# Start-up rework: QKV bias split prepared ahead of the rest, a separate signal to the first projection, and expert-weight loads issued during the first blocks

A Trainium2 kernel in raw Bass, reviewed for correctness before it was run.

## The reference

~~~python
import numpy as np
import jax
import jax.numpy as jnp
def _softmax(x, axis=-1):
    return jax.nn.softmax(x, axis=axis)
def _gelu(x):
    return jax.nn.gelu(x, approximate=True)
def _silu(x):
    return jax.nn.silu(x)
def _sigmoid(x):
    return jax.nn.sigmoid(x)
def _layernorm(x, axis=-1, eps=1e-05):
    m = jnp.mean(x, axis=axis, keepdims=True)
    v = jnp.var(x, axis=axis, keepdims=True)
    return (x - m) / jnp.sqrt(v + eps)
def _scatter_add(tgt, idx, src, axis=0):
    return tgt.at[idx].add(src)
def _segment_sum(src, seg, n):
    return jax.ops.segment_sum(src, seg, n)
kernel_name = 'mk_seq_preln_d1_jaxref_r4_48b1ac'
def setup_inputs(seed: int=0):
    np.random.seed(seed)
    _w = jnp.asarray
    def _L0_attn_setup():
        import jax, jax.numpy as jnp
        import numpy as np
        B, N, D, H = (4, 1024, 256, 16)
        HD = D // H
        MLP = 4 * D
        def _ln(x, w, b):
            m = x.mean(-1, keepdims=True)
            v = x.var(-1, keepdims=True)
            return (x - m) / jnp.sqrt(v + 1e-05) * w + b
        key = jax.random.key(seed)
        ks = jax.random.split(key, 12)
        s = 1.0 / np.sqrt(D)
        sm = 1.0 / np.sqrt(MLP)
        return {'q_x': jax.random.normal(ks[0], (B, N, D), jnp.float32), 'ln1_w': jnp.ones((D,), jnp.float32), 'ln1_b': jnp.zeros((D,), jnp.float32), 'wq': jax.random.normal(ks[1], (D, D), jnp.float32) * s, 'bq': jnp.zeros((D,), jnp.float32), 'wk': jax.random.normal(ks[2], (D, D), jnp.float32) * s, 'bk': jnp.zeros((D,), jnp.float32), 'wv': jax.random.normal(ks[3], (D, D), jnp.float32) * s, 'bv': jnp.zeros((D,), jnp.float32), 'wo': jax.random.normal(ks[4], (D, D), jnp.float32) * s, 'bo': jnp.zeros((D,), jnp.float32), 'ln2_w': jnp.ones((D,), jnp.float32), 'ln2_b': jnp.zeros((D,), jnp.float32), 'fc_w': jax.random.normal(ks[5], (D, MLP), jnp.float32) * s, 'fc_b': jnp.zeros((MLP,), jnp.float32), 'proj_w': jax.random.normal(ks[6], (MLP, D), jnp.float32) * sm, 'proj_b': jnp.zeros((D,), jnp.float32)}
    _L0_attn_in = _L0_attn_setup()
    def _L0_ffn_setup():
        import jax, jax.numpy as jnp
        import numpy as np
        B, T, D = (4, 1024, 256)
        E = 8
        TOP_K = 2
        FFN = 768
        HALF = FFN // 2
        def _kaiming_uniform(key, shape, fan_in):
            bound = 1.0 / np.sqrt(fan_in)
            return jax.random.uniform(key, shape, jnp.float32, -bound, bound)
        key = jax.random.key(seed)
        ks = jax.random.split(key, 7)
        x = jax.random.normal(ks[0], (B, T, D), jnp.float32)
        gate_w = _kaiming_uniform(ks[1], (E, D), D) * 0.01
        w_up = _kaiming_uniform(ks[2], (E, FFN, D), D)
        w_down = _kaiming_uniform(ks[3], (E, D, HALF), HALF)
        sg_gate = _kaiming_uniform(ks[4], (HALF, D), D)
        sg_up = _kaiming_uniform(ks[5], (HALF, D), D)
        sg_down = _kaiming_uniform(ks[6], (D, HALF), HALF)
        return {'x': x, 'gate_w': gate_w, 'w_up': w_up, 'w_down': w_down, 'sg_gate': sg_gate, 'sg_up': sg_up, 'sg_down': sg_down}
    _L0_ffn_in = _L0_ffn_setup()
    _d = {'L0_attn_q_x': _L0_attn_in['q_x'], 'L0_attn_ln1_w': _L0_attn_in['ln1_w'], 'L0_attn_ln1_b': _L0_attn_in['ln1_b'], 'L0_attn_wq': _L0_attn_in['wq'], 'L0_attn_bq': _L0_attn_in['bq'], 'L0_attn_wk': _L0_attn_in['wk'], 'L0_attn_bk': _L0_attn_in['bk'], 'L0_attn_wv': _L0_attn_in['wv'], 'L0_attn_bv': _L0_attn_in['bv'], 'L0_attn_wo': _L0_attn_in['wo'], 'L0_attn_bo': _L0_attn_in['bo'], 'L0_attn_ln2_w': _L0_attn_in['ln2_w'], 'L0_attn_ln2_b': _L0_attn_in['ln2_b'], 'L0_attn_fc_w': _L0_attn_in['fc_w'], 'L0_attn_fc_b': _L0_attn_in['fc_b'], 'L0_attn_proj_w': _L0_attn_in['proj_w'], 'L0_attn_proj_b': _L0_attn_in['proj_b'], 'L0_ffn_gate_w': _L0_ffn_in['gate_w'], 'L0_ffn_w_up': _L0_ffn_in['w_up'], 'L0_ffn_w_down': _L0_ffn_in['w_down'], 'L0_ffn_sg_gate': _L0_ffn_in['sg_gate'], 'L0_ffn_sg_up': _L0_ffn_in['sg_up'], 'L0_ffn_sg_down': _L0_ffn_in['sg_down']}
    _x0 = _d['L0_attn_q_x']
    _d['L0_attn_q_x'] = jax.random.normal(jax.random.fold_in(jax.random.key(seed), 1), (16, 512, 256), dtype=_x0.dtype)
    del _x0
    return _d
def reference(L0_attn_q_x, L0_attn_ln1_w, L0_attn_ln1_b, L0_attn_wq, L0_attn_bq, L0_attn_wk, L0_attn_bk, L0_attn_wv, L0_attn_bv, L0_attn_wo, L0_attn_bo, L0_attn_ln2_w, L0_attn_ln2_b, L0_attn_fc_w, L0_attn_fc_b, L0_attn_proj_w, L0_attn_proj_b, L0_ffn_gate_w, L0_ffn_w_up, L0_ffn_w_down, L0_ffn_sg_gate, L0_ffn_sg_up, L0_ffn_sg_down):
    def _L0_attn_ref(q_x, ln1_w, ln1_b, wq, bq, wk, bk, wv, bv, wo, bo, ln2_w, ln2_b, fc_w, fc_b, proj_w, proj_b):
        import jax, jax.numpy as jnp
        import numpy as np
        B, N, D, H = (4, 1024, 256, 16)
        HD = D // H
        MLP = 4 * D
        def _ln(x, w, b):
            m = x.mean(-1, keepdims=True)
            v = x.var(-1, keepdims=True)
            return (x - m) / jnp.sqrt(v + 1e-05) * w + b
        b, n, c = q_x.shape
        xn = _ln(q_x, ln1_w, ln1_b)
        q = (xn @ wq + bq).reshape(b, n, H, HD).transpose(0, 2, 1, 3)
        k = (xn @ wk + bk).reshape(b, n, H, HD).transpose(0, 2, 1, 3)
        v = (xn @ wv + bv).reshape(b, n, H, HD).transpose(0, 2, 1, 3)
        fq = jax.nn.elu(q) + 1.0
        fk = jax.nn.elu(k) + 1.0
        kv = jnp.einsum('bhnd,bhne->bnde', fk, v)
        qkv = jnp.einsum('bhnd,bnde->bhne', fq, kv)
        k_sum = fk.sum(axis=1)
        qk = jnp.einsum('bhnd,bnd->bhn', fq, k_sum)
        attn = qkv / (qk[..., None] + 1e-06)
        attn = attn.transpose(0, 2, 1, 3).reshape(b, n, c)
        attn = attn @ wo + bo
        x = q_x + attn
        h = _ln(x, ln2_w, ln2_b)
        h = jax.nn.gelu(h @ fc_w + fc_b, approximate=False)
        return x + (h @ proj_w + proj_b)
    def _L0_ffn_ref(x, gate_w, w_up, w_down, sg_gate, sg_up, sg_down):
        import jax, jax.numpy as jnp
        import numpy as np
        B, T, D = (4, 1024, 256)
        E = 8
        TOP_K = 2
        FFN = 768
        HALF = FFN // 2
        def _kaiming_uniform(key, shape, fan_in):
            bound = 1.0 / np.sqrt(fan_in)
            return jax.random.uniform(key, shape, jnp.float32, -bound, bound)
        b, t, d = x.shape
        xf = x.reshape(b * t, d)
        N = xf.shape[0]
        logits = xf @ gate_w.T
        topk_logits, topk_idx = jax.lax.top_k(logits, TOP_K)
        topk_w = jax.nn.softmax(topk_logits.astype(jnp.float32), axis=-1).astype(x.dtype)
        comb = jnp.zeros((N, E), x.dtype).at[jnp.arange(N)[:, None], topk_idx].add(topk_w)
        wg = w_up[:, :HALF, :]
        wu = w_up[:, HALF:, :]
        out = jnp.zeros_like(xf)
        for e in range(E):
            g = xf @ wg[e].T
            u = xf @ wu[e].T
            y = jax.nn.silu(g) * u @ w_down[e].T
            out = out + comb[:, e:e + 1] * y
        shared = jax.nn.silu(xf @ sg_gate.T) * (xf @ sg_up.T) @ sg_down.T
        return (shared + out).reshape(b, t, d)
    x = L0_attn_q_x
    x = x + _L0_attn_ref(_layernorm(x, axis=-1), L0_attn_ln1_w, L0_attn_ln1_b, L0_attn_wq, L0_attn_bq, L0_attn_wk, L0_attn_bk, L0_attn_wv, L0_attn_bv, L0_attn_wo, L0_attn_bo, L0_attn_ln2_w, L0_attn_ln2_b, L0_attn_fc_w, L0_attn_fc_b, L0_attn_proj_w, L0_attn_proj_b)
    x = x + _L0_ffn_ref(_layernorm(x, axis=-1), L0_ffn_gate_w, L0_ffn_w_up, L0_ffn_w_down, L0_ffn_sg_gate, L0_ffn_sg_up, L0_ffn_sg_down)
    return x
_drawn_inputs = setup_inputs
def setup_inputs(seed=0):
    import zlib
    import numpy as np
    out = dict(_drawn_inputs(seed))
    spreads = {'L0_attn_ln1_w': (1.0, 0.2),
     'L0_attn_ln1_b': (0.0, 0.652),
     'L0_attn_bq': (0.0, 0.8),
     'L0_attn_bk': (0.0, 0.8),
     'L0_attn_bv': (0.0, 0.565),
     'L0_attn_bo': (0.0, 0.1),
     'L0_attn_ln2_w': (1.0, 0.2),
     'L0_attn_ln2_b': (0.0, 0.1),
     'L0_attn_fc_b': (0.0, 0.1),
     'L0_attn_proj_b': (0.0, 0.1)}
    factors = {'L0_attn_wq': 3.189}
    for name, (base, spread) in spreads.items():
        noise = np.random.default_rng([zlib.crc32(name.encode()), seed]).standard_normal(out[name].shape)
        drawn = base * np.exp(spread * noise) if base else spread * noise
        out[name] = jnp.asarray(drawn.astype(out[name].dtype))
    for name, factor in factors.items():
        out[name] = (out[name] * factor).astype(out[name].dtype)
    return out
~~~

## The kernel before

This version passed the check below.

Parts that the change does not touch are left out, as marked.

~~~python
from contextlib import ExitStack
import concourse.bass as bass
from concourse import mybir
FP32 = mybir.dt.float32
BF16 = mybir.dt.bfloat16
INT32 = mybir.dt.int32
UINT32 = mybir.dt.uint32
ALU = mybir.AluOpType
ACT = mybir.ActivationFunctionType
AX = mybir.AxisListType
P = 128
TOKENS = 16 * 512
D = 256
KC = D // P
HEADS = 16
HD = D // HEADS
MLP = 4 * D
FCH = MLP // P
EXPERTS = 8
HALF = 384
HCH = HALF // P
TPB = 4
BLOCK = TPB * P
BLOCKS = TOKENS // BLOCK
EPS = 1e-5
REGION = TOKENS + P
SORTED_TILES = 2 * TOKENS // P + EXPERTS
SPARE_TILES = EXPERTS
ROW = D + 4
C_TOK, C_W0, C_W1, C_E0 = D, D + 1, D + 2, D + 3
EXW = KC * 2 * HALF + HCH * D
POOL_TILE = 3
POOL_HEADS = 4
DVE_HEADS = HEADS - POOL_HEADS
ORDER = (POOL_TILE, 0, 1, 2)
POOL_STEPS, DVE_STEPS = 23, 82
HE = HD + 1
def build(nc, x, wqkv, b_tok, ln1w, ln1b, ln2w, ln2b, wo, fc_w, fc_b, proj_w, gate_w, sg_up, sg_down,
          experts, out):
    ctx = ExitStack()
    with ctx:
        def sb(name, shape, dt=FP32):
            return ctx.enter_context(nc.sbuf_tensor(name, shape, dt))
        def sem(name):
            return ctx.enter_context(nc.semaphore(name))
        x_blk = x.rearrange("(b t p) d -> b p t d", t=TPB, p=P)
        out_blk = out[0:TOKENS, :].rearrange("(b t p) d -> b p t d", t=TPB, p=P)
        rows_sorted = nc.dram_tensor("rows_sorted", [EXPERTS * REGION + SPARE_TILES * P, ROW], FP32,
# ... lines 49 to 55 left out
        sgdn_sb = sb("sgdn_sb", [P, HCH, D])
        exp_sb = sb("exp_sb", [P, EXPERTS, EXW])
        ln_sb = sb("ln_sb", [P, 4, KC])
        fcb_sb = sb("fcb_sb", [P, FCH])
        ones_bf = sb("ones_bf", [P, P], BF16)
        before_bf = sb("before_bf", [P, P], BF16)
        bias_bf = sb("bias_bf", [P, 5 * D], BF16)
        ident = sb("ident", [P, P])
        xin = sb("xin", [P, TPB, D])
# ... lines 65 to 70 left out
        fqk_pool = sb("fqk_pool", [P, 2, HEADS, HD])
        prod = sb("prod", [P, HEADS * HE * HD])
        prod_pool = sb("prod_pool", [P, HEADS * HE * HD])
        qkv = [sb(f"qkv{j}", [P, HEADS, HE]) for j in range(2)]
# ... lines 75 to 114 left out
        tok_i = [sb(f"tok_i{j}", [P, 1], INT32) for j in range(2)]
        xg = [prod[:, j * ROW:(j + 1) * ROW] for j in range(2)]
        xgT = [prod[:, 1024 + j * D:1024 + (j + 1) * D] for j in range(2)]
        hg = prod[:, 2048:2048 + HALF]
        hact = prod[:, 2560:2560 + HALF]
        hgT = [prod[:, 3072 + j * HALF:3072 + (j + 1) * HALF] for j in range(2)]
        tab_e, tab_ei, tab_row = (prod[:, 3840 + i * SORTED_TILES:3840 + (i + 1) * SORTED_TILES]
                                  for i in range(3))
        tab_ei, tab_row = tab_ei.bitcast(INT32), tab_row.bitcast(INT32)
        w_row = [prod[:, 4280 + j:4281 + j] for j in range(2)]
        w_tmp = prod[:, 4288:4290]
        meta = prod[:, 4296:4300]
        tiles_f, tiles_to, cnt_i = (prod[:, 4248 + i * EXPERTS:4248 + (i + 1) * EXPERTS] for i in range(3))
        cnt_i = cnt_i.bitcast(INT32)
        tab_first = prod_pool[:, 0:SORTED_TILES]
        iota_k = prod_pool[:, 1024:1024 + SORTED_TILES]
        bias_hi = prod_pool[:, 0:5 * D // 2].bitcast(BF16)
        yg = [prod_pool[:, j * D:(j + 1) * D] for j in range(2)]
        def bank(name):
            return ctx.enter_context(nc.psum_tensor(name, [P, 512], FP32))
        p_xT, p_q0, p_q1, p_core, p_b0, p_b1, p_b2, p_b3 = (
            bank(n) for n in ("p_xT", "p_q0", "p_q1", "p_core", "p_b0", "p_b1", "p_b2", "p_b3"))
        shared_bank = (p_b0, p_b2, p_b3)
        LOGITS, RANKS = 0, 2 * TPB * EXPERTS
        gate_bank, up_bank, y_bank = (p_q0, p_b0), (p_q1, p_b1), (p_b2, p_b3)
        weights_in = [sem(f"weights_in{j}") for j in range(3)]
        experts_in = sem("experts_in")
        pool_const = sem("pool_const")
        const_ready = sem("const_ready")
        tmp_ready = sem("tmp_ready")
        xin_loaded = sem("xin_loaded")
        ln1_var = sem("ln1_var")
        ln1_std = sem("ln1_std")
        ln1_scale = sem("ln1_scale")
        xhat_ready = sem("xhat_ready")
        scale_ready = sem("scale_ready")
        xT_psum = sem("xT_psum")
        xnT_ready = sem("xnT_ready")
        qkv_psum = sem("qkv_psum")
        qkv_taken = sem("qkv_taken")
        feat_ready = sem("feat_ready")
        pool_v_used = sem("pool_v_used")
        pool_qkv = sem("pool_qkv")
        share_ready = sem("share_ready")
        share_done = sem("share_done")
        attn_ready = sem("attn_ready")
        attnT_psum = sem("attnT_psum")
        attnT_ready = sem("attnT_ready")
        xres_loaded = sem("xres_loaded")
        a_ready = sem("a_ready")
        wo_psum = sem("wo_psum")
        ln2_var = sem("ln2_var")
# ... lines 167 to 216 left out
        def wait(eng, s, value):
            if not isinstance(value, int) or value > 0:
                eng.wait_ge(s, value)
        def stand_alone(eng):
            eng.sem_inc(waits_passed, 1)
        class Chain:
# ... lines 223 to 236 left out
                self.before, self.per_round = self.base + self.n, per_round
                self.base, self.n = self.before + done * per_round, 0
            def leave(self, rounds):
                assert self.n == self.per_round, f"{self.n} steps in a round"
                self.base, self.n = self.before + rounds * self.per_round, 0
        def announce(eng, ins, s, value):
            ins.then_inc(s, 1)
            eng.wait_ge(s, value)
        FIRST, LAST = 3, BLOCKS
        block = ctx.enter_context(nc.Block())
        @block.sync
        def _(sp):
            sp.dma_start(xin[:], x_blk[0]).then_inc(xin_loaded, 16)
            for dst, src in ((wqkv_sb, wqkv), (ln_sb[:, 0, :], ln1w), (ln_sb[:, 1, :], ln1b),
                             (ln_sb[:, 2, :], ln2w), (ln_sb[:, 3, :], ln2b), (fcb_sb, fc_b)):
                sp.dma_start(dst[:] if dst in (wqkv_sb, fcb_sb) else dst, src).then_inc(weights_in[0], 16)
            sp.dma_start(prod[:, 0:5 * D], b_tok.to_broadcast([P, 5 * D])).then_inc(weights_in[0], 16)
            for dst, src in ((wo_sb, wo), (fc_sb, fc_w), (proj_sb, proj_w)):
                sp.dma_start(dst[:], src).then_inc(weights_in[1], 16)
            for dst, src in ((gate_sb, gate_w), (sgup_sb, sg_up), (sgdn_sb, sg_down)):
                sp.dma_start(dst[:], src).then_inc(weights_in[2], 16)
            for e in range(EXPERTS):
                sp.dma_start(exp_sb[:, e, :], experts[e]).then_inc(experts_in, 16)
            sp.wait_ge(const_ready, 1)
            sp.dma_start(rows_sorted[EXPERTS * REGION:, :].rearrange("(j p) d -> p j d", p=P),
                         pad_row[:].unsqueeze(1).to_broadcast([P, SPARE_TILES, ROW])
                         ).then_inc(init_stored, 16)
            sp.dma_start(out[TOKENS:TOKENS + P, :], pad_row[:, 0:D]).then_inc(init_stored, 16)
            def body(c, core, stage_b, tail):
                if stage_b:
                    wait(sp, x1_read, c - 1)
                    sp.dma_start(xres[:], x_blk[bass.ds(c - 1, 1)].rearrange("b p t d -> p (b t) d")
                                 ).then_inc(xres_loaded, 16)
                if core and (not isinstance(c, int) or c < BLOCKS - 1):
                    wait(sp, xT_psum, 4 * (c + 1))
                    sp.dma_start(xin[:], x_blk[bass.ds(c + 1, 1)].rearrange("b p t d -> p (b t) d")
                                 ).then_inc(xin_loaded, 16)
                if tail:
                    wait(sp, out_ready, c - 1)
                    sp.dma_start(out_blk[bass.ds(c - 2, 1)].rearrange("b p t d -> p (b t) d"), x1[:]
                                 ).then_inc(out_stored, 16)
            for c in range(FIRST):
                body(c, True, c >= 1, c >= 2)
            with sp.Fori(FIRST, LAST - 1) as c:
                body(c, True, True, True)
            body(BLOCKS - 1, True, True, True)
            body(BLOCKS, False, True, True)
            body(BLOCKS + 1, False, False, True)
            sp.wait_ge(tables_ready, 1)
            sp.wait_ge(init_stored, 32)
            sp.wait_ge(pads_stored, 16 * EXPERTS)
            sp.wait_ge(scattered, 16 * 2 * TPB * BLOCKS)
            def load(k, j):
                row = sp.value_load(tab_row[0:1, bass.ds(k, 1)], min_val=0,
                                    max_val=EXPERTS * REGION + (SPARE_TILES - 1) * P)
                wait(sp, gT_psum, k - 1)
                wait(sp, xg_meta, k - 1)
                sp.dma_start(xg[j], rows_sorted[bass.ds(row, P), :]).then_inc(xg_loaded[j], 16)
            load(0, 0)
            load(1, 1)
            with sp.Fori(1, SORTED_TILES // 2) as m:
                load(2 * m, 0)
                load(2 * m + 1, 1)
            sp.wait_ge(out_stored, 16 * BLOCKS)
            sp.wait_ge(added, 16 * SORTED_TILES)
        @block.gpsimd
        def _(pool):
# ... lines 304 to 330 left out
            def heads(c, u):
# ... lines 332 to 334 left out
                done(g.tensor_tensor(
# ... lines 336 to 339 left out
                    .to_broadcast([P, HD, POOL_HEADS, HE]), ALU.mult))
                announce(pool, halve(qkv[u % 2][:, DVE_HEADS:, :].rearrange("p h e -> p (h e)"), at),
                         share_done, 3 * c + u)
            def scatter(c):
# ... lines 344 to 357 left out
            def gate_shared(c):
                wait(pool, up_taken, 2 * HCH * (c - 1))
                announce(pool, g.tensor_tensor(sg_g, sg_g, sg_u, ALU.mult), shared_h, c - 1)
            def body(c, core, stage_b, tail):
                if tail:
                    gate_shared(c)
                    scatter(c)
                if core:
# ... lines 366 to 371 left out
                    heads(c, 1)
                    announce(pool, halve(kv_pool[:].rearrange("p d e -> p (d e)"), first=4), pool_v_used, c + 1)
                if stage_b:
                    wait(pool, xres_loaded, 16 * c)
                    wait(pool, ln2_var, c)
                    announce(pool, g.tensor_tensor(xres[:], xres[:], xmid[:], ALU.add), xsum_ready, c)
                if core:
                    heads(c, 2)
                    done(g.tensor_tensor(
# ... lines 381 to 383 left out
                        kv_pool[:].unsqueeze(2).to_broadcast([P, HD, HEADS, HE]), ALU.mult))
                    announce(pool, halve(qkv_pool[:].rearrange("p h e -> p (h e)")), pool_qkv, c + 1)
                    heads(c, 3)
            for c in range(FIRST):
# ... lines 388 to 416 left out
        def _(act):
# ... lines 418 to 426 left out
            def take_qkv(c, u):
                n = 4 * c + u
                wait(act, qkv_psum, n + 1)
                wait(act, feat_ready, n)
                a.activation(eqk[:], p_q0[:], ACT.Exp)
                a.activation(rqk[:], p_q0[:], ACT.Relu)
                v = p_q1[:, 0:D].rearrange("p (h e) -> p h e", h=HEADS)
                if u == 0:
                    wait(act, pool_v_used, c)
                    ins = a.activation(v_pool[:, :, 0:HD], v, ACT.Copy)
                else:
                    ins = a.activation(v_dve[u % 2][:].rearrange("p e h -> p h e"), v, ACT.Copy)
                ins.then_inc(qkv_taken, 1)
# ... lines 440 to 446 left out
            def take_pair(c, banks, psum, ready):
                for k, bnk in enumerate(banks):
                    wait(act, psum, KC * (c - 1) + k + 1)
                    a.activation(bT[:, k, :], bnk[:], ACT.Copy).then_inc(ready, 1)
            def take_shared(c, parts):
                for n in parts:
                    wait(act, up_psum, 2 * HCH * (c - 1) + n + 1)
                    dst, func = ((sg_g, ACT.Silu), (sg_u, ACT.Copy))[n % 2]
# ... lines 455 to 457 left out
            def body(c, core, stage_b, tail):
                more = core and (not isinstance(c, int) or c < BLOCKS - 1)
                if core:
                    take_x(c, 2)
# ... lines 462 to 565 left out
        def _(dve):
# ... lines 567 to 599 left out
            def features(c, u):
# ... lines 601 to 605 left out
                else:
                    done.later(v.scalar_tensor_tensor(fq[u % 2][:].rearrange("p h d -> p (h d)"), eqk[:, 0:D], 1.0,
                                                      rqk[:, 0:D], ALU.min, ALU.add))
                    ins = v.scalar_tensor_tensor(
                        fkT, eqk[:, D:2 * D].rearrange("p (h d) -> p d h", h=HEADS), 1.0,
                        rqk[:, D:2 * D].rearrange("p (h d) -> p d h", h=HEADS), ALU.min, ALU.add)
                announce(dve, ins, feat_ready, n + 1)
            fkT = p_core[:, 0:D].rearrange("p (d h) -> p d h", d=HD)
            kv_first = 512 - HE * HD
            kvT = p_core[:, kv_first:512].rearrange("p (e d) -> p e d", e=HE)
            def kv_products(u):
                done.later(v.tensor_reduce(kvT[:, HD, :], fkT, AX.X, ALU.add))
                done.later(v.tensor_tensor(
                    prod[:, 0:HD * HD * HEADS].rearrange("p (e d h) -> p e d h", e=HD, d=HD),
                    fkT.unsqueeze(1).to_broadcast([P, HD, HD, HEADS]),
                    v_dve[u % 2][:].unsqueeze(2).to_broadcast([P, HD, HD, HEADS]), ALU.mult))
            def kv_sums(half):
                n = HD * HD // 2
                done.later(v.tensor_reduce(
                    p_core[:, kv_first + half * n:kv_first + (half + 1) * n],
                    prod[:, half * n * HEADS:(half + 1) * n * HEADS].rearrange("p (a h) -> p a h", h=HEADS),
                    AX.X, ALU.add))
            def share(c, u):
                done.sync()
                announce(dve, v.tensor_copy(kvT_pool[:], kvT), share_ready, 3 * c + u)
            def q_products(u):
                done.sync()
                done.later(v.tensor_tensor(
                    prod[:, 0:DVE_HEADS * HE * HD].rearrange("p (h e d) -> p h e d", h=DVE_HEADS, e=HE),
                    fq[u % 2][:, 0:DVE_HEADS].unsqueeze(2).to_broadcast([P, DVE_HEADS, HE, HD]),
                    kvT.unsqueeze(1).to_broadcast([P, DVE_HEADS, HE, HD]), ALU.mult))
            def q_sums(u):
                done.sync()
                done.later(v.tensor_reduce(
                    qkv[u % 2][:, 0:DVE_HEADS].rearrange("p h e -> p (h e)"),
                    prod[:, 0:DVE_HEADS * HE * HD].rearrange("p (a d) -> p a d", d=HD), AX.X, ALU.add))
            def divide_1(src):
                return done.later(v.tensor_scalar(den[:], src[:, :, HD], 1e-6, None, ALU.add))
# ... lines 644 to 661 left out
            def residual_1(c):
                wait(dve, a_ready, TPB * c)
                wait(dve, wo_psum, c)
                flat = xmid[:].rearrange("p t d -> p (t d)")
                for k, bnk in enumerate((p_b2, p_b3)):
                    done.later(v.tensor_tensor(flat[:, 512 * k:512 * k + 512],
                                               flat[:, 512 * k:512 * k + 512], bnk[:], ALU.add))
                done.sync()
                stats(lambda t: xmid[:, t, :], mv_b)
                announce(dve, v.tensor_scalar(sq_b[:], mv_b[:, :, 1], 1.0, EPS, ALU.mult, ALU.add),
                         ln2_var, c)
            def residual_2(c):
                wait(dve, xsum_ready, c)
                wait(dve, out_stored, 16 * (c - 1))
                flat, res = (z[:].rearrange("p t d -> p (t d)") for z in (x1, xres))
                for k, bnk in enumerate((p_b0, p_b1)):
                    wait(dve, proj_psum, 2 * (c - 1) + k + 1)
                    done(v.tensor_tensor(flat[:, 512 * k:512 * k + 512],
                                         res[:, 512 * k:512 * k + 512], bnk[:], ALU.add))
                    for t in range(TPB // 2 * k, TPB // 2 * (k + 1)):
                        done.later(v.bn_stats(st6[:, t, :], x1[:, t, :]))
                averages(mv_b)
                announce(dve, v.tensor_scalar(sq_b[:], mv_b[:, :, 1], 1.0, EPS, ALU.mult, ALU.add),
                         x1_read, c)
            def choose(c):
# ... lines 687 to 693 left out
                for t in range(TPB):
                    done.later(v.max_index(top_i[:, t, :], top_v[:, t, :], logit[t]))
                announce(dve, v.tensor_tensor(gap[:], top_v[:, :, 1], top_v[:, :, 0], ALU.subtract),
                         gap_ready, c)
                wait(dve, scattered, 16 * 2 * TPB * (c - 1))
# ... lines 699 to 704 left out
                done.sync()
                announce(dve, v.tensor_tensor(chosen[:], onehot[:, 0], onehot[:, 1], ALU.add),
                         chosen_ready, c)
            def place(c):
# ... lines 709 to 714 left out
                done.later(v.tensor_tensor(
                    slot_w[:].rearrange("p s t e -> p s (t e)"),
                    onehot[:].rearrange("p s t e -> p s (t e)"),
                    rank[:].rearrange("p t e -> p (t e)").unsqueeze(1).to_broadcast([P, 2, n]), ALU.mult))
                announce(dve, v.tensor_tensor(free_row[:], free_row[:], p_b1[:, RANKS + n:RANKS + n + EXPERTS],
                                              ALU.add), ranks_read, c)
                done.sync()
                with nc.allow_low_precision(reason="row numbers are whole and below 2^24"):
                    done.later(v.tensor_reduce(slot[:], slot_w[:].rearrange("p s t e -> p (s t) e"),
                                               AX.X, ALU.add))
            def weights(c):
                wait(dve, gap_exp, c)
                done(v.tensor_scalar(gap[:], gap_e[:], 1.0, None, ALU.add))
                done(v.reciprocal(rows[:, :, C_W0], gap[:]))
                announce(dve, v.tensor_tensor(rows[:, :, C_W1], gap_e[:], rows[:, :, C_W0], ALU.mult),
                         slots_ready, c)
            def finish(c):
                wait(dve, down_psum, c - 1)
                flat = x1[:].rearrange("p t d -> p (t d)")
                done.later(v.tensor_tensor(flat[:, 0:512], flat[:, 0:512], p_b0[:], ALU.add))
                announce(dve, v.tensor_tensor(flat[:, 512:1024], flat[:, 512:1024], p_b1[:], ALU.add),
                         out_ready, c - 1)
            def body(c, core, stage_b, tail):
                last = isinstance(c, int) and c >= BLOCKS - 1
                if core:
                    features(c, 1)
# ... lines 741 to 778 left out
                        features(c + 1, 0)
                if stage_b:
                    choose(c)
                if core:
                    q_sums(3)
                    wait(dve, pool_qkv, c + 1)
                    second = divide_2(divide_1(qkv_pool))
                    wait(dve, attnT_psum, KC * c)
                    done(divide_3(second, c, POOL_TILE, qkv_pool))
                    wait(dve, share_done, 3 * c + 3)
                    second = divide_2(divide_1(qkv[1]))
                    announce(dve, divide_3(second, c, 2, qkv[1]), attn_ready, c + 1)
                if stage_b:
                    place(c)
                    weights(c)
            dve.wait_ge(pool_const, 4)
            ln1_stats(0)
            announce(dve, v.memset(act_tmp[:], 0.0), tmp_ready, 1)
            ln1_scales(0)
            dve.wait_ge(weights_in[0], 16 * 7)
            dve.wait_ge(pool_const, 6)
            left = prod[:, 0:5 * D]
            part = prod[:, 5 * D:10 * D]
            done(v.memset(bias_bf[:], 0.0))
            for row in (0, 32, 64):
                done(v.tensor_copy(bias_bf[row:row + 1, :], left[row:row + 1, :]))
                if row < 64:
                    done(v.tensor_copy(bias_hi, left))
                    done(v.tensor_copy(part, bias_hi))
                    done(v.tensor_tensor(left, left, part, ALU.subtract))
            done(v.tensor_copy(free_row[:], iota_r[:]))
            done(v.memset(pad_row[:, D:ROW], 0.0))
            done(v.tensor_scalar(pad_row[:, C_TOK:C_TOK + 1], iota_p[:], float(TOKENS), None, ALU.add))
            announce(dve, v.memset(pad_row[:, 0:D], 0.0), const_ready, 1)
            features(0, 0)
            for c in range(FIRST):
                body(c, True, c >= 1, c >= 2)
            with dve.Fori(FIRST, LAST - 1) as c:
                done.enter(c - FIRST, DVE_STEPS)
                body(c, True, True, True)
                done.leave(LAST - 1 - FIRST)
            body(BLOCKS - 1, True, True, True)
            body(BLOCKS, False, True, True)
            announce(dve, v.tensor_scalar(pad_at[:], free_row[:], iota_p[:, 0:1], None, ALU.add), pads_at, 1)
            done(v.tensor_tensor(tiles_f, free_row[:], iota_r[:], ALU.subtract))
            done(v.tensor_scalar(cnt_i, tiles_f, float(P - 1), None, ALU.add))
            done(v.tensor_scalar(cnt_i, cnt_i, P.bit_length() - 1, None, ALU.arith_shift_right))
            done(v.tensor_copy(tiles_f, cnt_i))
            done(v.tensor_copy(tiles_to, tiles_f))
            for e in range(1, EXPERTS):
                done(v.tensor_tensor(tiles_to[:, e:e + 1], tiles_to[:, e:e + 1], tiles_to[:, e - 1:e], ALU.add))
            over = prod[:, 0:SORTED_TILES * EXPERTS].rearrange("p (k e) -> p k e", e=EXPERTS)
            wide = [P, SORTED_TILES, EXPERTS]
            dve.wait_ge(pool_const, 7)
# ... lines 833 to 837 left out
            done(v.tensor_reduce(tab_first, over, AX.X, ALU.add))
            done(v.tensor_tensor(tab_first, iota_k, tab_first, ALU.subtract))
            done(v.tensor_scalar(tab_first, tab_first, float(P), None, ALU.mult))
            announce(dve, v.scalar_tensor_tensor(tab_row, tab_e, float(REGION), tab_first,
                                                 ALU.mult, ALU.add), tables_ready, 1)
            body(BLOCKS + 1, False, False, True)
            def keep_meta(k, j):
                dve.wait_ge(xg_loaded[j], 16 * (k // 2 + 1) if isinstance(k, int) else 8 * (k - j) + 16)
                announce(dve, v.tensor_copy(meta, xg[j][:, D:ROW]), xg_meta, k + 1)
            def meta_weights(k, j):
                wait(dve, added, 16 * (k - 1))
# ... lines 849 to 851 left out
                done(v.scalar_tensor_tensor(w_tmp[:, 1:2], w_tmp[:, 0:1], 0.0, w1, ALU.is_equal, ALU.mult))
                announce(dve, v.scalar_tensor_tensor(w_row[j], w0, w_tmp[:, 0:1], w_tmp[:, 1:2],
                                                     ALU.mult, ALU.add), w_ready, k + 1)
            def gated(k, j):
                dve.wait_ge(g_act, k + 1)
                dve.wait_ge(gu_psum, k + 1)
                wait(dve, hgT_psum, k)
                announce(dve, v.tensor_tensor(hg, hact, up_bank[j][:, 0:HALF], ALU.mult), hg_ready, k + 1)
            def take_hT(k, j):
                dve.wait_ge(hgT_psum, k + 1)
                wait(dve, y_psum, k - 1)
                announce(dve, v.tensor_copy(hgT[j], p_core[:, 0:HALF]), hgT_ready, k + 1)
            def tile(k, j):
                keep_meta(k, j)
# ... lines 866 to 869 left out
            tile(1, 1)
            with dve.Fori(1, SORTED_TILES // 2) as m:
                done.enter(m - 1, 6)
                tile(2 * m, 0)
                tile(2 * m + 1, 1)
                done.leave(SORTED_TILES // 2 - 1)
        @block.tensor
        def _(pe):
            t_ = nc.tensor
            def project_x(c, u, part):
                n = 4 * c + u
                if part == "T":
                    wait(pe, xhat_ready, TPB * (c + 1))
                    wait(pe, xnT_ready, n)
                    for k in range(KC):
                        ins = t_.transpose(p_xT[:, k * P:(k + 1) * P],
                                           xin[:, ORDER[u], k * P:(k + 1) * P], ident[:])
                    ins.then_inc(xT_psum, 1)
                else:
                    wait(pe, xnT_ready, n + 1)
                    wait(pe, qkv_taken, n)
                    for bnk, lo, hi in ((p_q0, 0, 512), (p_q1, 512, 768)):
                        for k in range(KC):
                            t_.matmul(bnk[:, 0:hi - lo], xnT[u % 2][:, k, :], wqkv_sb[:, k, lo:hi],
                                      start=k == 0, stop=False)
                        ins = t_.matmul(bnk[:, 0:hi - lo], ones_bf[:], bias_bf[:, lo:hi],
                                        start=False, stop=True)
                    ins.then_inc(qkv_psum, 1)
            def transpose_block(src, banks, ready, tile_ready=None):
                for t in range(TPB):
                    if tile_ready:
                        tile_ready(t)
                    for k, bnk in enumerate(banks):
                        ins = t_.transpose(bnk[:, t * P:(t + 1) * P], src[:, t, k * P:(k + 1) * P], ident[:])
                        if t == TPB - 1:
                            ins.then_inc(ready, 1)
            def to_tokens(src, chunks, w, banks, bias_at, ready, at_last_chunk=None, between=None,
                          per_bank=False):
                for t in range(TPB):
                    o = banks[t // 2][:, (t % 2) * D:(t % 2 + 1) * D]
                    if t >= 2 and between:
                        between(t - 2)
                    for k in range(chunks):
                        if t == 0 and k == chunks - 1 and at_last_chunk:
                            at_last_chunk()
                        ins = t_.matmul(o, src[:, k, t * P:(t + 1) * P], w[:, k, :], start=k == 0,
                                        stop=bias_at is None and k == chunks - 1)
                    if bias_at is not None:
                        ins = t_.matmul(o, ones_bf[:], bias_bf[:, bias_at:bias_at + D], start=False, stop=True)
                    if t % 2 == 1 and (t == TPB - 1 or per_bank):
                        ins.then_inc(ready, 1)
            def body(c, core, stage_b, tail):
                more = core and (not isinstance(c, int) or c < BLOCKS - 1)
                if core:
                    project_x(c, 2, "T")
                if stage_b:
                    wait(pe, attn_ready, c)
                    wait(pe, ranks_read, c - 1)
                    wait(pe, up_taken, 2 * HCH * (c - 1) - 2)
                    transpose_block(attn, (p_b0, p_b1), attnT_psum)
                if core:
                    project_x(c, 3, "T")
                if stage_b:
                    if isinstance(c, int) and c == 1:
                        pe.wait_ge(weights_in[1], 16 * 3)
                        pe.wait_ge(weights_in[2], 16 * 3)
                    wait(pe, up_taken, 2 * HCH * (c - 1))
                    wait(pe, attnT_ready, KC * (c - 1) + 1)
                    to_tokens(bT, KC, wo_sb, (p_b2, p_b3), 3 * D, wo_psum,
                              at_last_chunk=lambda: wait(pe, attnT_ready, KC * c))
                if core:
                    project_x(c, 2, "P")
                if tail:
                    wait(pe, shared_h, c - 1)
                    if not stage_b:
                        wait(pe, ranks_read, c - 1)
                    to_tokens(sg_g, HCH, sgdn_sb, (p_b0, p_b1), None, down_psum)
                if stage_b:
                    transpose_block(hnorm, (p_b2, p_b3), hT_psum,
                                    lambda t: wait(pe, h_ready, TPB * (c - 1) + t + 1))
                if core:
                    project_x(c, 3, "P")
                if stage_b:
                    wait(pe, hT_ready, KC * (c - 1) + 1)
                    for f in range(FCH):
                        if f >= 2:
                            wait(pe, gelu_ready, FCH * (c - 1) + f - 1)
                        bnk = (p_b2, p_b3)[f % 2]
                        for k in range(KC):
                            if f == 0 and k == KC - 1:
                                wait(pe, hT_ready, KC * c)
                            ins = t_.matmul(bnk[:], fc_sb[:, k, f * P:(f + 1) * P], bT[:, k, :],
                                            start=k == 0, stop=k == KC - 1)
                        ins.then_inc(fc_psum, 1)
                    wait(pe, gelu_ready, FCH * c - 1)
                    wait(pe, out_ready, c - 1)
                    to_tokens(hid, FCH, proj_sb, (p_b0, p_b1), 4 * D, proj_psum,
                              at_last_chunk=lambda: wait(pe, gelu_ready, FCH * c),
                              between=(lambda u: project_x(c + 1, u, "T")) if more else None,
                              per_bank=True)
                elif more:
# ... lines 971 to 975 left out
                if stage_b:
# ... lines 977 to 985 left out
                    for n in range(2 * HCH):
                        if n >= 3:
                            wait(pe, up_taken, 2 * HCH * (c - 1) + n - 2)
                        lo = (n % 2) * HALF + (n // 2) * P
                        for k in range(KC):
                            ins = t_.matmul(shared_bank[n % 3][:], sgup_sb[:, k, lo:lo + P], bT[:, k, :],
                                            start=k == 0, stop=k == KC - 1)
                        ins.then_inc(up_psum, 1)
                        if n == 2:
                            ranks(c)
            def ranks(c):
                wait(pe, chosen_ready, c)
                for t in range(TPB + 1):
                    o = p_b1[:, RANKS + t * EXPERTS:RANKS + (t + 1) * EXPERTS]
                    for s in range(t):
                        ins = t_.matmul(o, ones_bf[:], chosen[:, s, :], start=s == 0, stop=s == TPB - 1)
                    if t < TPB:
                        t_.matmul(o, before_bf[:], chosen[:, t, :], start=t == 0, stop=True)
                ins.then_inc(ranks_psum, 1)
            pe.wait_ge(pool_const, 6)
            pe.wait_ge(weights_in[0], 16 * 7)
            project_x(0, 0, "T")
            project_x(0, 1, "T")
            pe.wait_ge(const_ready, 1)
            project_x(0, 0, "P")
            project_x(0, 1, "P")
            for c in range(FIRST):
                body(c, True, c >= 1, c >= 2)
            with pe.Fori(FIRST, LAST - 1) as c:
                body(c, True, True, True)
            body(BLOCKS - 1, True, True, True)
            body(BLOCKS, False, True, True)
            body(BLOCKS + 1, False, False, True)
            def expert(k):
                return pe.value_load(tab_ei[0:1, bass.ds(k, 1)], min_val=0, max_val=EXPERTS - 1)
            def exp_w(e, lo, hi):
                return exp_sb[:, bass.ds(e, 1), lo:hi].rearrange("p a n -> p (a n)")
            def gT(k, j):
                pe.wait_ge(xg_loaded[j], 16 * (k // 2 + 1) if isinstance(k, int) else 8 * (k - j) + 16)
                wait(pe, gT_ready, k)
                for c in range(KC):
                    ins = t_.transpose(p_xT[:, c * P:(c + 1) * P], xg[j][:, c * P:(c + 1) * P], ident[:])
                ins.then_inc(gT_psum, 1)
            def gate_up(k, j, e):
                pe.wait_ge(gT_ready, k + 1)
                wait(pe, hg_ready, k - 1)
                for bnk, lo, ready in ((gate_bank[j], 0, gate_psum), (up_bank[j], HALF, gu_psum)):
                    for c in range(KC):
                        at = c * 2 * HALF + lo
                        ins = t_.matmul(bnk[:, 0:HALF], xgT[j][:, c * P:(c + 1) * P],
                                        exp_w(e, at, at + HALF), start=c == 0, stop=c == KC - 1)
                    ins.then_inc(ready, 1)
# ... lines 1038 to 1051 left out
            pe.wait_ge(tables_ready, 1)
            pe.wait_ge(experts_in, 16 * EXPERTS)
            gT(0, 0)
            gate_up(0, 0, expert(0))
# ... lines 1056 to 1073 left out
def kernel(**inputs):
# ... lines 1075 to 1081 left out
    w_up, w_down = get("ffn_w_up"), get("ffn_w_down")
    experts = np.concatenate([
        w_up.transpose(0, 2, 1).reshape(EXPERTS, KC, P, 2 * HALF).transpose(0, 2, 1, 3).reshape(EXPERTS, P, -1),
        w_down.transpose(0, 2, 1).reshape(EXPERTS, HCH, P, D).transpose(0, 2, 1, 3).reshape(EXPERTS, P, -1),
    ], axis=2)
    arrays = {
# ... lines 1088 to 1100 left out
        "sg_down": rows_of(get("ffn_sg_down").T),
        "experts": experts,
    }
    nc = bacc.Bacc("TRN2", target_bir_lowering=False, num_devices=1)
    feeds, args = {}, []
    for name, a in arrays.items():
        feeds[f"in_{name}"] = np.ascontiguousarray(a)
        args.append(nc.dram_tensor(f"in_{name}", list(a.shape), mybir.dt.from_np(a.dtype),
                                   kind="ExternalInput").ap())
    args.append(nc.dram_tensor("out_rows", [TOKENS + P, D], FP32, kind="ExternalOutput").ap())
# ... lines 1111 to 1114 left out
~~~

## The change

The change shortens the kernel's start. The three-term bf16 split of the bias row is now done in two column ranges, with the Q, K and V columns first. A new semaphore, `bias_ready`, lets the tensor engine finish its first projection while the vector engine prepares the remaining bias columns and constants. The projection runs all its weight matmuls before the bias matmuls, so only the bias matmuls wait. The eight expert-weight loads move from the opening DMA burst into blocks 1 and 2, four in each, so they do not compete with the first inputs.

~~~diff
--- before.py
+++ after.py
@@ -141,8 +141,9 @@
         experts_in = sem("experts_in")
         pool_const = sem("pool_const")
         const_ready = sem("const_ready")
         tmp_ready = sem("tmp_ready")
+        bias_ready = sem("bias_ready")
         xin_loaded = sem("xin_loaded")
         ln1_var = sem("ln1_var")
         ln1_std = sem("ln1_std")
         ln1_scale = sem("ln1_scale")
@@ -254,10 +255,8 @@
             for dst, src in ((wo_sb, wo), (fc_sb, fc_w), (proj_sb, proj_w)):
                 sp.dma_start(dst[:], src).then_inc(weights_in[1], 16)
             for dst, src in ((gate_sb, gate_w), (sgup_sb, sg_up), (sgdn_sb, sg_down)):
                 sp.dma_start(dst[:], src).then_inc(weights_in[2], 16)
-            for e in range(EXPERTS):
-                sp.dma_start(exp_sb[:, e, :], experts[e]).then_inc(experts_in, 16)
             sp.wait_ge(const_ready, 1)
             sp.dma_start(rows_sorted[EXPERTS * REGION:, :].rearrange("(j p) d -> p j d", p=P),
                          pad_row[:].unsqueeze(1).to_broadcast([P, SPARE_TILES, ROW])
                          ).then_inc(init_stored, 16)
@@ -270,8 +269,11 @@
                 if core and (not isinstance(c, int) or c < BLOCKS - 1):
                     wait(sp, xT_psum, 4 * (c + 1))
                     sp.dma_start(xin[:], x_blk[bass.ds(c + 1, 1)].rearrange("b p t d -> p (b t) d")
                                  ).then_inc(xin_loaded, 16)
+                if isinstance(c, int) and c in (1, 2):
+                    for e in range((c - 1) * EXPERTS // 2, c * EXPERTS // 2):
+                        sp.dma_start(exp_sb[:, e, :], experts[e]).then_inc(experts_in, 16)
                 if tail:
                     wait(sp, out_ready, c - 1)
                     sp.dma_start(out_blk[bass.ds(c - 2, 1)].rearrange("b p t d -> p (b t) d"), x1[:]
                                  ).then_inc(out_stored, 16)
@@ -796,17 +798,22 @@
             announce(dve, v.memset(act_tmp[:], 0.0), tmp_ready, 1)
             ln1_scales(0)
             dve.wait_ge(weights_in[0], 16 * 7)
             dve.wait_ge(pool_const, 6)
-            left = prod[:, 0:5 * D]
-            part = prod[:, 5 * D:10 * D]
             done(v.memset(bias_bf[:], 0.0))
-            for row in (0, 32, 64):
-                done(v.tensor_copy(bias_bf[row:row + 1, :], left[row:row + 1, :]))
-                if row < 64:
-                    done(v.tensor_copy(bias_hi, left))
-                    done(v.tensor_copy(part, bias_hi))
-                    done(v.tensor_tensor(left, left, part, ALU.subtract))
+            for lo, hi in ((0, 3 * D), (3 * D, 5 * D)):
+                left, part, high = prod[:, lo:hi], prod[:, 5 * D + lo:5 * D + hi], bias_hi[:, lo:hi]
+                for row in (0, 32, 64):
+                    ins = v.tensor_copy(bias_bf[row:row + 1, lo:hi], left[row:row + 1, :])
+                    if row < 64:
+                        done(ins)
+                        done(v.tensor_copy(high, left))
+                        done(v.tensor_copy(part, high))
+                        done(v.tensor_tensor(left, left, part, ALU.subtract))
+                if lo == 0:
+                    announce(dve, ins, bias_ready, 1)
+                else:
+                    done(ins)
             done(v.tensor_copy(free_row[:], iota_r[:]))
             done(v.memset(pad_row[:, D:ROW], 0.0))
             done(v.tensor_scalar(pad_row[:, C_TOK:C_TOK + 1], iota_p[:], float(TOKENS), None, ALU.add))
             announce(dve, v.memset(pad_row[:, 0:D], 0.0), const_ready, 1)
@@ -887,12 +894,16 @@
                     ins.then_inc(xT_psum, 1)
                 else:
                     wait(pe, xnT_ready, n + 1)
                     wait(pe, qkv_taken, n)
-                    for bnk, lo, hi in ((p_q0, 0, 512), (p_q1, 512, 768)):
+                    parts = ((p_q0, 0, 512), (p_q1, 512, 768))
+                    for bnk, lo, hi in parts:
                         for k in range(KC):
                             t_.matmul(bnk[:, 0:hi - lo], xnT[u % 2][:, k, :], wqkv_sb[:, k, lo:hi],
                                       start=k == 0, stop=False)
+                    if isinstance(n, int) and n == 0:
+                        pe.wait_ge(bias_ready, 1)
+                    for bnk, lo, hi in parts:
                         ins = t_.matmul(bnk[:, 0:hi - lo], ones_bf[:], bias_bf[:, lo:hi],
                                         start=False, stop=True)
                     ins.then_inc(qkv_psum, 1)
             def transpose_block(src, banks, ready, tile_ready=None):
@@ -930,8 +941,9 @@
                 if core:
                     project_x(c, 3, "T")
                 if stage_b:
                     if isinstance(c, int) and c == 1:
+                        pe.wait_ge(const_ready, 1)
                         pe.wait_ge(weights_in[1], 16 * 3)
                         pe.wait_ge(weights_in[2], 16 * 3)
                     wait(pe, up_taken, 2 * HCH * (c - 1))
                     wait(pe, attnT_ready, KC * (c - 1) + 1)
@@ -1005,9 +1017,8 @@
             pe.wait_ge(pool_const, 6)
             pe.wait_ge(weights_in[0], 16 * 7)
             project_x(0, 0, "T")
             project_x(0, 1, "T")
-            pe.wait_ge(const_ready, 1)
             project_x(0, 0, "P")
             project_x(0, 1, "P")
             for c in range(FIRST):
                 body(c, True, c >= 1, c >= 2)
~~~

## The check

The check is the build for the chip, then a run in the instruction-level simulator with its race detector on. The run must end, and the outputs must be finite and agree with the reference within bounds. The ways it can end:

A. it passes
B. a data race: two accesses to the same memory (SBUF, PSUM or DRAM) that nothing orders, a PSUM bank conflict among them
C. a semaphore race: a wait that different increments can meet, or an increment or clear that is not ordered with a wait and can change what the wait sees
D. deadlock or hang: instructions wait on each other for ever, whether the build finds the cycle, the simulator stops, or the run times out
E. NaN or inf turns up in an output or on the way
F. wrong values: finite, but they differ from the reference by more than the check allows
G. a read of memory that was never written or still holds another tile's data, or an access out of bounds
H. the build refuses the kernel: no space, an operand or instruction that the hardware rules do not allow, or a check of the builder such as low-precision accumulation
I. the chip stops the program with an error

## The review, before the run

**Bias columns in `bias_bf`.** DVE writes them and PE reads them. The whole tile is zeroed under `done(v.memset(bias_bf[:], 0.0))` before either range. For columns 0:768, the row-0 and row-32 copies pass through `done`, and the row-64 copy carries `announce(dve, ins, bias_ready, 1)`. A value of 1 therefore implies that all three rows and the memset have landed.

PE waits `pe.wait_ge(bias_ready, 1)` at n == 0, before its first bias matmul. Projections read only `bias_bf[:, lo:hi]` with hi ≤ 768. DVE then writes columns 768:1280, which are disjoint bytes.

The readers of columns 768:1280 are `to_tokens(..., 3 * D, ...)` and `to_tokens(..., 4 * D, ...)`. They first run at c == 1, behind the new `pe.wait_ge(const_ready, 1)`. `const_ready` follows the last `done(ins)` of the second range. Safe.

**What the old early `const_ready` wait on PE also ordered.** This place deserves the least trust, because the wait held back everything downstream of the first projection.
- `bias_hi` lies in `prod_pool`, which Pool uses as product space. Pool's first tile needs `fqk_pool`, which belongs to u == 0. `features(0, 0)` announces `feat_ready` after `const_ready` in DVE order. Pool's wait is in omitted lines, but it must wait for those features.
- Later Pool tiles consume `kvT_pool`, which DVE also produces after set-up.
- `left` and `part` lie in `prod`. During the blocks its visible writers are DVE itself, and SP writes `xg` only after `tables_ready`.
- ACT may now run `take_qkv(0, 0)` during set-up. It writes `eqk`, `rqk` and `v_pool`, none of which the visible set-up touches. Its next call waits for `feat_ready` 1, so it cannot run further ahead.
- PE still waits `pool_const` 6 and `weights_in[0]` 112 before anything else. The constants and `wqkv_sb` are covered as before.

**Split arithmetic.** For each range, `left`, `part` and `high` cover the same columns as before. `part` reaches at most column 2560 of 4352. `bias_hi` has 1280 bf16 columns, so `bias_hi[:, lo:hi]` fits. Slicing after a bitcast is already done with `tab_row`. The high, middle and low terms come out the same.

**PSUM.** The projection now holds two accumulation groups open, in `p_q0` and `p_q1`. These are different banks, so neither start flag clears the other's written bits; the Trainium skill's PSUM page limits that clearing to one bank. Within each bank the order remains k = 0, k = 1, bias. `qkv_psum` sits on the last matmul into `p_q1`, and the bias matmul into `p_q0` precedes it on PE. `wait(pe, qkv_taken, n)` still precedes both banks' first writes.

**Expert loads.** c == 1 issues e = 0..3 and c == 2 issues e = 4..7. The `isinstance(c, int)` test excludes the runtime loop, and the later integers are 15, 16 and 17. Eight DMAs give 128, matching `pe.wait_ge(experts_in, 16 * EXPERTS)`. `exp_sb` was filled at the start before, so no early scratch use can rely on it. The new issues add no wait on SP, and PE waits for `experts_in` only after all its blocks, so they cannot close a cycle.

**Chain counts.** DVE's pre-loop chain steps in this section go from 10 to 18. `enter` takes its base from the running count, and the loop body still has 82 steps. The announced row-64 copy is not also counted by `done`, and DVE waits for it through `bias_ready`.

**Deadlock.** `bias_ready` needs only `weights_in[0]`, `pool_const` and earlier DVE work, none of which needs the first projection. By c == 1, `attn_ready` has already implied `const_ready`. `features(0, 0)` waits for PE only after both signals have been given.

**Semaphores.** `bias_ready` has one increment and one value waited on. `const_ready` keeps its single increment.

The remaining doubt is an alias or a Pool wait in the omitted lines.

A 93%, B 3%, C 1%, D 1%, E 0.3%, F 0.7%, G 0.5%, H 0.4%, I 0.1%

Forecast: A.

## The result

The version passed the check.

## Which parts matter

Each of these was run through the same check:

- the change without its part at lines 258 to 259 (from `for e in range(EXPERTS):`) of the kernel before: passed the check
- the change without its part at lines 274 to 808 (from `if tail:`) of the kernel before: deadlocked ("DeadlockException: Deadlock detected! / simulate(): machine quiescent with 15 timeline(s) still parked — deadlock: /   core 0 I-1533: parked on SemWait { wait: SyncWait { sync_type: semaphore, id: 117, ant_name: Some("qkv_taken"), wait_mode: sem_ge_imm, wait_value: Some(1), wait_reg: None }, receive_overhead_ns: 7 }")
- the change without its part at lines 934 to 1009 (from `pe.wait_ge(weights_in[1], 16 * 3)`) of the kernel before: passed the check

## Why

The version passed, so nothing in it faulted under the simulator and its race detector. The riskiest place is the handover of `bias_bf`, which is now made in two steps.

**Columns 0:768 of `bias_bf`.** DVE zeroes the whole tile under `done(v.memset(bias_bf[:], 0.0))`. It then writes rows 0, 32 and 64 for `lo == 0`, with the first two copies under `done(ins)`. The row-64 copy carries `announce(dve, ins, bias_ready, 1)`, which attaches the increment to the copy itself. PE reads these columns only after `pe.wait_ge(bias_ready, 1)` at n == 0. The largest `hi` in `parts` is 768, which equals 3 * D, so DVE's later writes to 768:1280 touch other bytes. Announcing after row 32 would have let PE read row 64 while DVE wrote it. That variant is not run.

**Columns 768:1280.** Their readers pass `3 * D` and `4 * D` to `to_tokens`, first at c == 1. The line `pe.wait_ge(const_ready, 1)` stands before both. In PE's code order `wait(pe, attn_ready, c)` stands earlier still, and DVE announces `attn_ready` after `const_ready`. By reading, the new wait is therefore a second cover. Removing the early wait without adding the later one is not run.

**The run with lines 934 to 1009 left out.** It restores `pe.wait_ge(const_ready, 1)` before the first projection and drops the wait at c == 1. It passed. Moving that wait is therefore not needed for correctness, and the old position is compatible with `bias_ready`.

**The run with lines 274 to 808 left out.** It removes the expert loads in the blocks and also DVE's two-range split with its announcement. The `pe.wait_ge(bias_ready, 1)` stays.
- On PE, that wait stands before the bias matmuls, and so before `ins.then_inc(qkv_psum, 1)`.
- On ACT, `wait(act, qkv_psum, n + 1)` stands before `ins.then_inc(qkv_taken, 1)`.
- With no increment of `bias_ready` left in the program, PE stops, ACT never gets `qkv_psum`, and `qkv_taken` never reaches 1. The tool names a waiter on `qkv_taken` with `wait_value: Some(1)`.

The message does not print that waiter's engine. PE's own wait for `qkv_taken` 1 belongs to n == 1, behind the point where PE stops. DVE in `features(0, 0)` is the likely waiter, but its wait would be in lines left out.

**Expert loads.** Four DMAs at c == 1 and four at c == 2, at 16 each, give 128, the value in `pe.wait_ge(experts_in, 16 * EXPERTS)`. The test `isinstance(c, int)` keeps the runtime loop out. Loading only one half would have left PE waiting at 64 (not run). The run that keeps lines 258 to 259 issues sixteen loads, 256 in all, and passed. An excess over a `wait_ge` does not hang, and the double write of the same bytes raised no report.

**PSUM and chain counts.** Both projection groups are open together, but in `p_q0` and `p_q1`, which are separate banks. In each bank the `start=k == 0` matmul still comes first and the bias matmul last. DVE's chained steps from the memset through the split rise from 10 to 18. They lie before the loop, so `DVE_STEPS` is unaffected.

**Not settled.** No run isolates the reordered matmuls or the `bias_ready` wait. Pool's first use of `prod_pool`, which `bias_hi` shares, rests on lines left out and on the pass.

## On a chip

Nothing shown ran on a chip, so neither the result there nor a gain in start-up time is established. By the Trainium skill's DMA page the full count of 128 on `experts_in` does mean that all eight loads have landed. Its ScalarE page gives table errors for functions such as exp, and nothing shown says how closely the simulator models them.

## The review in hindsight

The forecast was right. The deciding step was to split `bias_bf` by columns, show that the projections read "only `bias_bf[:, lo:hi]` with hi ≤ 768", and place every reader of the rest behind `const_ready`. Its count of 128 for the expert loads and its step count from 10 to 18 also hold.

Its note that `bias_ready` needs nothing from the first projection is the right test for a cycle. The deadlocked run shows the other side: without the DVE announcement the wait cannot be met.

It correctly places the readers of the second column range behind the new `const_ready` wait. Only later, under deadlock, does it say that `attn_ready` already implies `const_ready`. By its own argument the new wait is redundant for ordering. It rightly kept its remaining doubt for Pool and aliases in omitted lines, which the pass covers without explaining.

## What to carry to other kernels

When one ready signal is split in two, list every reader by the byte range it touches and check that the early signal sits on the last write of its range, that the range's other writes are complete by then, and what else the old wait held back. A new wait and its increment must travel together: here, leaving out the producer's side while keeping PE's wait ended in a deadlock reported on a different semaphore. When loads move into a loop body, count issues over every integer and runtime trip against the wait, and remember that a surplus does not hang a `wait_ge`, but is a semaphore race if different increments can meet that wait.
